# A change to a kernel

A Trainium2 kernel in raw Bass. Each change is traced through the code before it is run; then its result is given, and at the end why.

## The inputs

From the reference program:

~~~python
kernel_name = 'mk_audio_tower_d1_tok_aud1d512_r4_4b5a0a'
~~~

The reference program's inputs, by name, type and shape:

~~~text
x: float32 [16, 120000]
L0_attn_basis: float32 [128, 128]
L0_attn_q_coeffs: float32 [128, 128]
L0_attn_k_coeffs: float32 [128, 128]
L0_attn_v_coeffs: float32 [128, 128]
L0_attn_o_coeffs: float32 [128, 128]
L0_attn_decay_logit: float32 []
L0_attn_out_scale: float32 []
L0_ffn_gate_w: float32 [8, 128]
L0_ffn_biases: float32 [8]
L0_ffn_w1: float32 [8, 128, 256]
L0_ffn_w3: float32 [8, 128, 256]
L0_ffn_w2: float32 [8, 256, 128]
L0_ffn_sw1: float32 [128, 256]
L0_ffn_sw3: float32 [128, 256]
L0_ffn_sw2: float32 [256, 128]
~~~

## The kernel

This version passes the check below. Parts that the changes do not touch are left out, as marked.

~~~python
from contextlib import ExitStack
import numpy as np
import concourse.bass as bass
from concourse import mybir
F32 = mybir.dt.float32
BF16 = mybir.dt.bfloat16
I32 = mybir.dt.int32
U32 = mybir.dt.uint32
ALU = mybir.AluOpType
ACT = mybir.ActivationFunctionType
AX = mybir.AxisListType
B = 16
SAMPLES = 120000
C = 128
FRAMES = 939
L = 120
TILES = 8
HT = TILES // 2
HTOK = HT * L
PTOK = TILES * L
REST = FRAMES - (TILES - 1) * L
CHUNKS = PTOK + 1
HID = 256
HC = HID // C
EW = 2 * HID + HC * C
E = 8
BITS = 7
EPS = 1e-5
TOP = 2
P = 128
ROW = C + 4
# ... lines 32 to 41 left out
def positive(n):
    return not isinstance(n, int) or n > 0
def cap(n, top):
    return min(n, top) if isinstance(n, int) else n
def audio_tower(nc, x_t, w_tok, basis_t, qc_t, kc_t, vc_t, oc_t, decay_logit, out_scale, gate_t,
                biases, experts, sw1, sw3, sw2, exp_bits, causal, ident, before, pad_idx, pad_dst,
                region, fill_base, tile_no, routed, results, out):
    with ExitStack() as ctx:
        def sb(name, shape, dt=F32):
            return ctx.enter_context(nc.sbuf_tensor(name, shape, dt))
# ... lines 52 to 56 left out
        gate_s = sb("gate_s", [C, E])
        bias_s = sb("bias_s", [C, E])
        experts_s = sb("experts_s", [C, E * EW])
        sw1_s = sb("sw1_s", [C, HID])
        sw3_s = sb("sw3_s", [C, HID])
        sw2_s = sb("sw2_s", [C, HC, C])
        ident_s = sb("ident_s", [C, C])
        scal = sb("scal", [C, 2])
        powers = sb("powers", [C, BITS + 1])
        decay_rev = sb("decay_rev", [C, C])
        decay_len = sb("decay_len", [C, 1])
        causal_s = sb("causal_s", [L, L + 1])
        factor = sb("factor", [L, L + 1])
        mask = sb("mask", [L, L + 1])
        half_neg = sb("half_neg", [L, TILES])
# ... lines 72 to 74 left out
        pad_idx_s = sb("pad_idx_s", [L, TILES * TOP])
# ... lines 76 to 79 left out
        resid = sb("resid", [L, B, TILES * C])
        x_in = [sb(f"x_in{u}", [C, CHUNKS]) for u in range(2)]
        xn = [sb(f"xn{u}", [L, TILES, C]) for u in range(2)]
        xn_dec = [sb(f"xn_dec{u}", [L, TILES, C]) for u in range(2)]
        xn_t = [sb(f"xn_t{u}", [C, PTOK]) for u in range(2)]
        q_t = [sb(f"q_t{u}", [C, PTOK]) for u in range(2)]
        q_dec = [sb(f"q_dec{u}", [C, PTOK]) for u in range(2)]
        prob = [sb(f"prob{u}", [L, PTOK]) for u in range(2)]
        state = [sb(f"state{u}", [C, TILES, C]) for u in range(2)]
        ret_t = sb("ret_t", [C, PTOK])
        xn2 = [sb(f"xn2{u}", [L, TILES, C]) for u in range(2)]
        xn2_t = sb("xn2_t", [C, PTOK])
        stats = sb("stats", [L, TILES, 6])
        mv1 = sb("mv1", [L, TILES, 2])
        mv2 = sb("mv2", [L, TILES, 2])
        ve1 = sb("ve1", [L, TILES])
        ve2 = sb("ve2", [L, TILES])
        rstd1 = sb("rstd1", [L, TILES])
        rstd2 = sb("rstd2", [L, TILES])
        raw = sb("raw", [L, TILES, E])
        biased = sb("biased", [L, TILES, E])
        top_raw = sb("top_raw", [L, TILES, 8])
        top_biased = sb("top_biased", [L, TILES, 8])
        top_idx = sb("top_idx", [L, TILES, 8], U32)
        idx_f = sb("idx_f", [L, TILES * TOP])
        iota_e = sb("iota_e", [L, E])
        chosen = sb("chosen", [L, TILES, TOP, E], BF16)
        assigned = sb("assigned", [L, TILES, E], BF16)
# ... lines 108 to 113 left out
        rows = [sb(f"rows{u}", [L, TOP, TILES, ROW]) for u in range(2)]
        top_val = sb("top_val", [L, B, TILES * TOP])
# ... lines 116 to 123 left out
        gated = sb("gated", [C, HTOK])
        hid = [sb(f"hid{u}", [C, HC, HTOK]) for u in range(2)]
# ... lines 126 to 139 left out
        ps = [ctx.enter_context(nc.psum_tensor(f"bank{i}", [C, 512], F32)) for i in range(8)]
        P_H, P_TR, P_QR, P_G, P_O, P_A1, P_A3, P_S = ps
# ... lines 142 to 146 left out
        passed_dve, passed_pool = sem("passed_dve"), sem("passed_pool")
        half_set, iota_set = sem("half_set"), sem("iota_set")
        x_loaded = [sem(f"x_loaded{u}") for u in range(2)]
        h_psum, h_saved = sem("h_psum"), sem("h_saved")
        stat_done, mean_done, ve1_done, rstd1_ready = sem("stat_done"), sem("mean_done"), sem("ve1_done"), sem("rstd1_ready")
        xn_ready, xn_dec_ready = sem("xn_ready"), sem("xn_dec_ready")
        xn_t_psum, xn_t_ready = sem("xn_t_psum"), sem("xn_t_ready")
        q_psum, q_ready, q_dec_ready = sem("q_psum"), sem("q_ready"), sem("q_dec_ready")
        g_psum, state_step = sem("g_psum"), sem("state_step")
        s_psum, prob_ready = sem("s_psum"), sem("prob_ready")
        r_psum, ret_ready = sem("r_psum"), sem("ret_ready")
        o_psum, h2_ready = sem("o_psum"), sem("h2_ready")
        stat2_done, mean2_done, ve2_done, rstd2_ready = sem("stat2_done"), sem("mean2_done"), sem("ve2_done"), sem("rstd2_ready")
        xn2_ready = sem("xn2_ready")
        xn2_t_psum, xn2_t_ready = sem("xn2_t_psum"), sem("xn2_t_ready")
        gate_psum, gate_saved = sem("gate_psum"), sem("gate_saved")
        route_step, idx_ready, place_step = sem("route_step"), sem("idx_ready"), sem("place_step")
        a1_psum, a3_psum, gated_ready, hid_ready = sem("a1_psum"), sem("a3_psum"), sem("gated_ready"), sem("hid_ready")
        y_psum, y_added = sem("y_psum"), sem("y_added")
        xn2_copied, ids_ready = sem("xn2_copied"), sem("ids_ready")
        chosen_ready, place_psum, place_read, dst_ready = sem("chosen_ready"), sem("place_psum"), sem("place_read"), sem("dst_ready")
        rows_zeroed, filler_ready = sem("rows_zeroed"), sem("filler_ready")
        rows_sent = [sem(f"rows_sent{u}") for u in range(2)]
# ... lines 170 to 179 left out
        HALVES = (1, 0)
        LOADS = 23
        block = ctx.enter_context(nc.Block())
        def stages(it, pair, u):
            def stage(lag):
                n = it - lag
                if isinstance(n, int) and not 0 <= n < B:
                    return None
                return n, (u - lag) % 2, pair + (u - lag) // 2
            return [stage(lag) for lag in range(5)]
# ... lines 190 to 272 left out
        def _(pool):
# ... lines 274 to 280 left out
            for u in range(2):
                nc.gpsimd.memset(rows[u][:], 0.0).then_inc(rows_zeroed, 1)
            pool.wait_ge(rows_zeroed, 3)
            nc.gpsimd.iota(filler[:, C:C + 1].bitcast(I32), [[0, 1]], base=NOWHERE, channel_multiplier=0).then_inc(filler_ready, 1)
            for u in range(2):
                nc.gpsimd.iota(rows[u][:, :, :, C:C + 1].rearrange("p k j o -> p k (j o)").bitcast(I32),
                               [[B * PTOK, TOP], [L, TILES]], base=(u - 2) * PTOK, channel_multiplier=1).then_inc(filler_ready, 1)
            pool.wait_ge(half_set, 1)
# ... lines 289 to 307 stand in the diff
                    pool.sem_inc(passed_pool, 1)
                    nc.gpsimd.tensor_scalar(ve1[:], mv1[:, :, 1], EPS, None, ALU.add).then_inc(ve1_done, 1)
# ... lines 310 to 325 stand in the diff
            for e in range(E):
                nc.gpsimd.indirect_dma_start(routed, bass.IndirectOffsetOnAxis(fill_dst[:, e:e + 1], 0), filler[:], None,
                                             bounds_check=ROWS - 1, oob_is_err=False).then_inc(filler_sent, 16)
            def slot_step(it, turn, n):
                s4 = slots(it, turn, n)[3]
                if s4:
                    t, v, used = s4
                    pool.wait_ge(ye_saved, t + 1)
                    pool.sem_inc(passed_pool, 1)
# ... lines 335 to 339 left out
        def _(act):
# ... lines 341 to 349 left out
            def step(it, pair, u):
                s1, s2, s3, s4, _ = stages(it, pair, u)
# ... lines 352 to 354 left out
                def save_xn_t(b, v, used, o):
                    hf = HALVES[o]
                    act.wait_ge(xn_t_psum, 2 * b + o + 1)
                    if positive(2 * b - 2):
                        act.wait_ge(s_psum, 2 * b - 2)
                    nc.scalar.copy(xn_t[v][:, hf * HTOK:(hf + 1) * HTOK], P_TR[:, 0:HTOK]).then_inc(xn_t_ready, 1)
                def save_ret(b, o):
                    hf = HALVES[o]
                    act.wait_ge(r_psum, 2 * b + o + 1)
                    if positive(2 * b):
                        act.wait_ge(o_psum, 2 * b)
                    nc.scalar.copy(ret_t[:, hf * HTOK:(hf + 1) * HTOK], P_QR[:, 0:HTOK]).then_inc(ret_ready, 1)
                def save_q(b, v, used, o):
                    hf = HALVES[o]
                    act.wait_ge(q_psum, 2 * b + o + 1)
# ... lines 370 to 415 stand in the diff
            def slot_step(it, turn, n):
                s1, s2, s3, _ = slots(it, turn, n)
                if s1:
                    t, v, used = s1
                    act.wait_ge(xg_t_psum, t + 1)
                    if positive(t - 1):
                        act.wait_ge(a_psum, t - 1)
                    nc.scalar.copy(xg_t[v % 2], P_T[v % 2][:, 0:P]).then_inc(xg_t_ready, 1)
                if s2:
                    t, v, used = s2
# ... lines 426 to 429 left out
                if s3:
                    t, v, used = s3
# ... lines 432 to 444 left out
        def _(dve):
# ... lines 446 to 462 left out
            for n in range(BITS):
# ... lines 464 to 466 left out
                nc.vector.scalar_tensor_tensor(out=factor[:], in0=bits_s[:, n, :], scalar=powers[0:L, n:n + 1],
                                               in1=factor[:], op0=ALU.mult, op1=ALU.max).then_inc(mask_step, 1)
                dve.wait_ge(mask_step, m + 2)
                last = nc.vector.tensor_tensor(mask[:], mask[:], factor[:], ALU.mult)
                last.then_inc(mask_step, 1)
                m += 3
            dve.wait_ge(mask_step, m)
            dve.wait_ge(pw_step, nstep + 1)
            nc.vector.tensor_scalar(factor[:, 0:1], mask[:, 0:1], 1.0, None, ALU.mult).then_inc(consts_ready, 1)
            dve.wait_ge(iota_set, 4)
            dve.wait_ge(filler_ready, 3)
            nc.vector.tensor_copy(before_s[:], before_f[:]).then_inc(consts_ready, 1)
            def means(b, src, done, aggregated, mv, count):
                dve.sem_inc(passed_dve, 1)
                for t in range(TILES):
                    last = nc.vector.bn_stats(stats[:, t, :], src[:, t * C:(t + 1) * C])
                last.then_inc(done, 1)
                dve.wait_ge(done, count + 1)
                dve.sem_inc(passed_dve, 1)
                for t in range(TILES):
# ... lines 487 to 605 stand in the diff
                    nc.vector.tensor_reduce(assigned_sum[:], assigned[:].rearrange("p j e -> p e j"), AX.X, ALU.add).then_inc(place_step, 1)
                    dve.wait_ge(place_step, 4 * b + 1)
                    dve.wait_ge(place_read, b + 1)
                    nc.vector.tensor_tensor(taken[:], taken[:], assigned_sum[:], ALU.add).then_inc(place_step, 1)
                    nc.vector.tensor_tensor(chosen_place[:].rearrange("p (j k) e -> p j k e", k=TOP), chosen[:],
                                            place[:].unsqueeze(2).to_broadcast([L, TILES, TOP, E]), ALU.mult).then_inc(place_step, 1)
                    dve.wait_ge(place_step, 4 * b + 3)
                    nc.vector.tensor_reduce(place_sum[:], chosen_place[:], AX.X, ALU.add).then_inc(place_step, 1)
                    if positive(used):
                        dve.wait_ge(rows_sent[z], 16 * TOP * TILES * used)
                    dve.wait_ge(place_step, 4 * b + 4)
# ... lines 617 to 622 stand in the diff
            nc.vector.tensor_scalar(count_i[:], P_O[0:1, 0:E], P - 1.0, None, ALU.add).then_inc(table_step, 1)
            dve.wait_ge(table_step, 1)
            nc.vector.tensor_scalar(tiles_i[:], count_i[:], 7, None, ALU.logical_shift_right).then_inc(table_step, 1)
            dve.wait_ge(table_step, 2)
            nc.vector.tensor_copy(tiles_f[:], tiles_i[:]).then_inc(table_step, 1)
            dve.wait_ge(table_step, 3)
            nc.vector.tensor_tensor_scan(tiles_end[:], ones_e[:], tiles_f[:], 0.0, ALU.mult, ALU.add).then_inc(table_step, 1)
            dve.wait_ge(table_step, 4)
            dve.wait_ge(xn_dec_ready, B)
# ... lines 632 to 671 left out
            def add_back(b, u, used):
                dve.wait_ge(y_loaded[u], 64 * used + 64)
                for k in range(TOP):
                    if k:
                        dve.wait_ge(first_added, b + 1)
                    for t in range(TILES):
                        n = L if t < TILES - 1 else REST
                        part = resid[0:n, b, t * C:(t + 1) * C]
# ... lines 680 to 687 left out
        def _(pe):
# ... lines 689 to 691 left out
            for n in range(4):
                last = nc.tensor.matmul(P_H[:, n * C:(n + 1) * C], coef[:, n + 1, :], coef[:, 0, :], start=True, stop=True)
            last.then_inc(proj_psum, 1)
            pe.wait_ge(proj_saved, 1)
            nc.tensor.matmul(P_TR[:, 0:C], proj_t[:, 0, :], proj_t[:, 1, :], start=True, stop=True)
            nc.tensor.matmul(P_TR[:, C:2 * C], proj_t[:, 2, :], proj_t[:, 3, :], start=True, stop=True).then_inc(fold_psum, 1)
            pe.wait_ge(fold_saved, 2)
            def step(it, pair, u):
                s1, s2, s3, s4, _ = stages(it, pair, u)
# ... lines 701 to 706 stand in the diff
                        m = (HT * o + j) * L
                        nc.tensor.matmul(P_H[0:L, j * C:(j + 1) * C], x_in[u][:, m:m + L], w_tok_s[:, 0, :], start=True, stop=False)
                        last = nc.tensor.matmul(P_H[0:L, j * C:(j + 1) * C], x_in[u][:, m + 1:m + 1 + L], w_tok_s[:, 1, :], start=False, stop=True)
                    last.then_inc(h_psum, 1)
                def turn(b, v, used, o):
                    if o == 0:
# ... lines 713 to 720 stand in the diff
                def retrieve(b, w, used, o):
                    if o == 0:
                        pe.wait_ge(prob_ready, 2 * b + 2)
                        pe.wait_ge(state_step, 7 * b + 7)
                        pe.wait_ge(q_dec_ready, 2 * b + 2)
                        pe.wait_ge(q_ready, 2 * b + 2)
                    if positive(2 * b + o):
                        pe.wait_ge(ret_ready, 2 * b + o)
                    for j in range(HT):
                        c = HT * HALVES[o] + j
                        tok = slice(c * L, (c + 1) * L)
                        dst = P_QR[:, j * L:(j + 1) * L]
                        last = nc.tensor.matmul(dst, xn[w][:, c, :], prob[w][:, tok], start=True, stop=(c == TILES - 1))
                        if c < TILES - 1:
                            last = nc.tensor.matmul(dst, state[w][:, c, :], q_dec[w][:, tok], start=False, stop=True)
                    last.then_inc(r_psum, 1)
                def queries(b, v, used, o):
                    pe.wait_ge(xn_t_ready, 2 * b + o + 1)
                    if positive(2 * b + o):
                        pe.wait_ge(q_ready, 2 * b + o)
                    if positive(2 * b):
                        pe.wait_ge(ret_ready, 2 * b)
                    cols = slice(HALVES[o] * HTOK, (HALVES[o] + 1) * HTOK)
                    nc.tensor.matmul(P_QR[:, 0:HTOK], wqk[:], xn_t[v][:, cols], start=True, stop=True).then_inc(q_psum, 1)
                def project(b, o):
                    pe.wait_ge(ret_ready, 2 * b + o + 1)
                    if positive(2 * b + o):
                        pe.wait_ge(h2_ready, 2 * b + o)
                    if positive(b - 1):
                        pe.wait_ge(place_read, b - 1)
                    for j in range(HT):
                        c = HT * HALVES[o] + j
                        last = nc.tensor.matmul(P_O[0:L, j * C:(j + 1) * C], ret_t[:, c * L:(c + 1) * L], wvo[:], start=True, stop=True)
                    last.then_inc(o_psum, 1)
# ... lines 755 to 760 stand in the diff
                        last = nc.tensor.matmul(P_G[:, n * C:(n + 1) * C], xn_dec[v][:, c, :], xn[v][:, c, :], start=True, stop=True)
                    last.then_inc(g_psum, 1)
                def scores(b, v, used, o):
                    pe.wait_ge(q_ready, 2 * b + o + 1)
                    if positive(2 * b + o):
                        pe.wait_ge(prob_ready, 2 * b + o)
                    for j in range(HT):
                        c = HT * HALVES[o] + j
# ... lines 769 to 840 stand in the diff
                    nc.tensor.matmul(P_O[0:L, 0:TILES * E], ones_s[:, 0:L], taken[:].unsqueeze(1).to_broadcast([L, TILES, E]), start=False, stop=False)
                    for j in range(TILES - 1):
                        last = nc.tensor.matmul(P_O[0:L, (j + 1) * E:TILES * E], ones_s[:, 0:L],
# ... lines 844 to 849 stand in the diff
            nc.tensor.matmul(P_O[:, 0:E], ones_s[:], taken[:], start=True, stop=True).then_inc(count_psum, 1)
            pe.wait_ge(table_ready, 1)
            expert = []
            def slot_step(it, turn, n):
                s1, s2, s3, s4 = slots(it, turn, n)
                if n % 4 == 0:
                    expert[:] = table_entries(mybir.EngineType.PE, slot_w, it, 8, (E - 1) * EW)
                if s1:
                    t, v, used = s1
                    pe.wait_ge(xg_loaded[v], 16 * used + 16)
                    nc.tensor.transpose(P_T[v % 2][:, 0:P], xg[v][:, 0:C], ident_s[:]).then_inc(xg_t_psum, 1)
                if s2:
                    t, v, used = s2
                    pe.wait_ge(xg_t_ready, t + 1)
                    nc.tensor.matmul(P_A[v % 2][:], xg_t[v % 2], experts_s[:, bass.ds(expert[n % 4 + 3], 2 * HID)], start=True, stop=True).then_inc(a_psum, 1)
                if s3:
                    t, v, used = s3
# ... lines 867 to 870 left out
                if s4:
                    t, v, used = s4
# ... lines 873 to 934 left out
~~~

## The check

Each version is built for the chip and then run in the instruction-level simulator with its race detector on. The run must end, and the outputs must be finite and agree with the reference within bounds. A version can fail by a data race, a semaphore race, a deadlock, NaN or inf, wrong values, a read of memory that it has not written, or a refusal by the build. The simulator fills memory that was never written with NaN and refuses most reads of bytes that still belong to an earlier tile.

## Change 1, to the kernel above

~~~diff
--- before.py
+++ after.py
@@ -289,19 +289,26 @@
             pool.wait_ge(consts_ready, 1)
             def step(it, pair, u):
                 s1, _, s3, _, s5 = stages(it, pair, u)
-                def send_rows(b, v, used, part):
-                    if part == 0:
-                        pool.wait_ge(dst_ready, b + 1)
-                        pool.wait_ge(xn2_copied, 2 * b + 2)
-                        pool.wait_ge(ids_ready, b + 1)
-                        pool.sem_inc(passed_pool, 1)
-                    for n in (range(0, 6), range(6, 11), range(11, 16))[part]:
+                def send_rows(b, v, used, slices):
+                    for n in slices:
                         j, k = n // TOP, n % TOP
                         nc.gpsimd.indirect_dma_start(routed, bass.IndirectOffsetOnAxis(dst[v][:, n:n + 1], 0),
                                                      rows[v][:, k, j, :], None, bounds_check=ROWS - 1,
                                                      oob_is_err=False).then_inc(rows_sent[v], 16)
                 if s5:
-                    send_rows(*s5, 0)
+                    b = s5[0]
+                    pool.wait_ge(dst_ready, b + 1)
+                    pool.wait_ge(xn2_copied, 2 * b + 2)
+                    pool.wait_ge(ids_ready, b + 1)
+                    pool.sem_inc(passed_pool, 1)
+                    send_rows(*s5, range(14))
+                if s3:
+                    b = s3[0]
+                    pool.wait_ge(mean2_done, b + 1)
+                    pool.sem_inc(passed_pool, 1)
+                    nc.gpsimd.tensor_scalar(ve2[:], mv2[:, :, 1], EPS, None, ALU.add).then_inc(ve2_done, 1)
+                    pool.wait_ge(ve2_done, b + 1)
+                    nc.gpsimd.tensor_tensor(rstd2[:], ve2[:], half_neg[:], ALU.pow).then_inc(rstd2_ready, 1)
                 if s1:
                     b = s1[0]
                     pool.wait_ge(mean_done, b + 1)
@@ -310,16 +317,7 @@
                     pool.wait_ge(ve1_done, b + 1)
                     nc.gpsimd.tensor_tensor(rstd1[:], ve1[:], half_neg[:], ALU.pow).then_inc(rstd1_ready, 1)
                 if s5:
-                    send_rows(*s5, 1)
-                if s3:
-                    b = s3[0]
-                    pool.wait_ge(mean2_done, b + 1)
-                    pool.sem_inc(passed_pool, 1)
-                    nc.gpsimd.tensor_scalar(ve2[:], mv2[:, :, 1], EPS, None, ALU.add).then_inc(ve2_done, 1)
-                    pool.wait_ge(ve2_done, b + 1)
-                    nc.gpsimd.tensor_tensor(rstd2[:], ve2[:], half_neg[:], ALU.pow).then_inc(rstd2_ready, 1)
-                if s5:
-                    send_rows(*s5, 2)
+                    send_rows(*s5, range(14, TOP * TILES))
             steps(pool, step)
             pool.wait_ge(filler_ready, 3)
             pool.wait_ge(fill_dst_ready, 1)
@@ -370,46 +368,58 @@
                     if positive(2 * b - 2):
                         act.wait_ge(q_dec_ready, 2 * b - 2)
                     nc.scalar.copy(q_t[v][:, hf * HTOK:(hf + 1) * HTOK], P_QR[:, 0:HTOK]).then_inc(q_ready, 1)
+                def save_xn2_t(b, z, used, o):
+                    hf = HALVES[o]
+                    act.wait_ge(xn2_t_psum, 2 * b + o + 1)
+                    if positive(b):
+                        act.wait_ge(a3_psum, 2 * HC * b)
+                        act.wait_ge(gate_psum, b)
+                    nc.scalar.copy(xn2_t[:, hf * HTOK:(hf + 1) * HTOK], P_TR[:, 0:HTOK]).then_inc(xn2_t_ready, 1)
+                def gates(b, n):
+                    act.wait_ge(a1_psum, 2 * HC * b + n + 1)
+                    if positive(2 * HC * b + n):
+                        act.wait_ge(hid_ready, 2 * HC * b + n)
+                    nc.scalar.activation(gated[:], P_A1[:, 0:HTOK], ACT.Silu).then_inc(gated_ready, 1)
+                def fill_rows(b, z, used, k):
+                    if k == 0:
+                        act.wait_ge(xn2_ready, b + 1)
+                        if positive(used):
+                            act.wait_ge(rows_sent[z], 16 * TOP * TILES * used)
+                    nc.scalar.copy(rows[z][:, k, :, 0:C], xn2[z][:]).then_inc(xn2_copied, 1)
+                if s4:
+                    save_xn2_t(*s4, 0)
+                if s3:
+                    save_ret(s3[0], 0)
+                if s4:
+                    save_xn2_t(*s4, 1)
                 if s1:
                     save_h(s1[0], 0)
                 if s2:
                     save_xn_t(*s2, 0)
-                if s3:
-                    save_ret(s3[0], 0)
+                if s4:
+                    gates(s4[0], 0)
+                if s3:
+                    save_ret(s3[0], 1)
+                if s2:
+                    save_xn_t(*s2, 1)
+                if s4:
+                    gates(s4[0], 1)
+                    fill_rows(*s4, 0)
+                if s2:
+                    save_q(*s2, 0)
                 if s1:
                     save_h(s1[0], 1)
                 if s2:
-                    save_xn_t(*s2, 1)
-                if s3:
-                    save_ret(s3[0], 1)
-                if s2:
-                    save_q(*s2, 0)
                     save_q(*s2, 1)
-                if s1:
-                    b = s1[0]
+                    b, v, _ = s2
                     act.wait_ge(xn_ready, b + 1)
                     if positive(2 * b - 2):
                         act.wait_ge(g_psum, 2 * b - 2)
-                    nc.scalar.activation(xn_dec[u][:], xn[u][:], ACT.Copy, scale=mask[:, 0:1]).then_inc(xn_dec_ready, 1)
-                if s4:
-                    b, z, used = s4
-                    for o in range(2):
-                        hf = HALVES[o]
-                        act.wait_ge(xn2_t_psum, 2 * b + o + 1)
-                        if positive(b):
-                            act.wait_ge(y_psum, 2 * b)
-                            act.wait_ge(gate_psum, b)
-                        nc.scalar.copy(xn2_t[:, hf * HTOK:(hf + 1) * HTOK], P_TR[:, 0:HTOK]).then_inc(xn2_t_ready, 1)
-                    for n in range(2 * HC):
-                        act.wait_ge(a1_psum, 2 * HC * b + n + 1)
-                        if positive(2 * HC * b + n):
-                            act.wait_ge(hid_ready, 2 * HC * b + n)
-                        nc.scalar.activation(gated[:], P_A1[:, 0:HTOK], ACT.Silu).then_inc(gated_ready, 1)
-                    act.wait_ge(xn2_ready, b + 1)
-                    if positive(used):
-                        act.wait_ge(rows_sent[z], 16 * TOP * TILES * used)
-                    for k in range(TOP):
-                        nc.scalar.copy(rows[z][:, k, :, 0:C], xn2[z][:]).then_inc(xn2_copied, 1)
+                    nc.scalar.activation(xn_dec[v][:], xn[v][:], ACT.Copy, scale=mask[:, 0:1]).then_inc(xn_dec_ready, 1)
+                if s4:
+                    fill_rows(*s4, 1)
+                    gates(s4[0], 2)
+                    gates(s4[0], 3)
             steps(act, step)
             act.wait_ge(route_step, 4 * B)
             nc.scalar.activation(top_val[:], top_val[:], ACT.Sigmoid).then_inc(share_sig, 1)
@@ -487,119 +497,50 @@
                     last = nc.vector.bn_aggr(mv[:, t, :], stats[:, t, :])
                 last.then_inc(aggregated, 1)
             def step(it, pair, u):
-                s1, s2, s3, s4, _ = stages(it, pair, u)
-                if s1:
-                    b = s1[0]
-                    dve.wait_ge(h_saved, 2 * b + 2)
-                    if positive(b):
-                        dve.wait_ge(rstd1_ready, b)
-                    means(b, resid[:, b, :], stat_done, mean_done, mv1, b)
-                for o in range(2):
+                s1, s2, s3, s4, s5 = stages(it, pair, u)
+                def hidden(b, n):
+                    o, hc = n // HC, n % HC
+                    g = 2 * HC * b + n
+                    dve.wait_ge(gated_ready, g + 1)
+                    dve.wait_ge(a3_psum, g + 1)
+                    if positive(2 * b + o - 1):
+                        dve.wait_ge(y_psum, 2 * b + o - 1)
+                    nc.vector.tensor_tensor(hid[o][:, hc, :], gated[:], P_A3[:, 0:HTOK], ALU.mult).then_inc(hid_ready, 1)
+                def add_half(b, o, bank, made, added):
                     hf = HALVES[o]
-                    if s2:
-                        b, v, _ = s2
-                        cols = slice(hf * HTOK, (hf + 1) * HTOK)
-                        dve.wait_ge(q_ready, 2 * b + o + 1)
-                        if positive(2 * b - 2):
-                            dve.wait_ge(r_psum, 2 * b - 2)
-                        nc.vector.tensor_tensor(q_dec[v][:, cols].rearrange("p (j t) -> p j t", t=L),
-                                                q_t[v][:, cols].rearrange("p (j t) -> p j t", t=L),
-                                                decay_rev[:, C - L:C].unsqueeze(1).to_broadcast([C, HT, L]),
-                                                ALU.mult).then_inc(q_dec_ready, 1)
-                    if s3:
-                        b, w, _ = s3
-                        dve.wait_ge(o_psum, 2 * b + o + 1)
-                        part = resid[:, b, hf * 512:(hf + 1) * 512]
-                        nc.vector.tensor_tensor(part, P_O[0:L, :], part, ALU.add).then_inc(h2_ready, 1)
-                if s3:
-                    b, w, _ = s3
-                    dve.wait_ge(h2_ready, 2 * b + 2)
-                    means(b, resid[:, b, :], stat2_done, mean2_done, mv2, b)
-                if s2:
-                    b, v, _ = s2
+                    dve.wait_ge(made, 2 * b + o + 1)
+                    part = resid[:, b, hf * 512:(hf + 1) * 512]
+                    nc.vector.tensor_tensor(part, bank[0:L, :], part, ALU.add).then_inc(added, 1)
+                def decay_queries(b, v, o):
+                    cols = slice(HALVES[o] * HTOK, (HALVES[o] + 1) * HTOK)
+                    dve.wait_ge(q_ready, 2 * b + o + 1)
                     if positive(2 * b - 2):
                         dve.wait_ge(r_psum, 2 * b - 2)
-                    for o in range(2):
-                        hf = HALVES[o]
-                        dve.wait_ge(g_psum, 2 * b + o + 1)
-                        for n, c in enumerate((7, 6, 5, 4) if hf else (3, 2, 1)):
-                            part = P_G[:, n * C:(n + 1) * C]
-                            if c == TILES - 1:
-                                nc.vector.tensor_copy(state[v][:, c - 1, :], part).then_inc(state_step, 1)
-                            else:
-                                dve.wait_ge(state_step, 7 * b + (7 - c))
-                                nc.vector.scalar_tensor_tensor(out=state[v][:, c - 1, :], in0=state[v][:, c, :],
-                                                               scalar=decay_len[:, 0:1], in1=part,
-                                                               op0=ALU.mult, op1=ALU.add).then_inc(state_step, 1)
-                        dve.wait_ge(s_psum, 2 * b + o + 1)
-                        cols = slice(hf * HTOK, (hf + 1) * HTOK)
-                        nc.vector.tensor_tensor(prob[v][:, cols].rearrange("p (j t) -> p j t", t=L),
-                                                P_S[0:L, 0:HTOK].rearrange("p (j t) -> p j t", t=L),
-                                                mask[:, 1:L + 1].unsqueeze(1).to_broadcast([L, HT, L]),
-                                                ALU.mult).then_inc(prob_ready, 1)
-                if s1:
-                    b = s1[0]
-                    dve.wait_ge(rstd1_ready, b + 1)
-                    if positive(2 * b - 2):
-                        dve.wait_ge(r_psum, 2 * b - 2)
-                    if positive(b - 1):
-                        dve.wait_ge(xn_dec_ready, b - 1)
-                    for t in range(TILES):
-                        last = nc.vector.tensor_scalar(xn[u][:, t, :], resid[:, b, t * C:(t + 1) * C],
-                                                       mv1[:, t, 0:1], rstd1[:, t:t + 1], ALU.subtract, ALU.mult)
-                    last.then_inc(xn_ready, 1)
-                if s3:
-                    b, w, _ = s3
-                    dve.wait_ge(rstd2_ready, b + 1)
-                    if positive(2 * b - 2):
-                        dve.wait_ge(xn2_t_psum, 2 * b - 2)
-                        dve.wait_ge(xn2_copied, 2 * b - 2)
-                    for t in range(TILES):
-                        last = nc.vector.tensor_scalar(xn2[w][:, t, :], resid[:, b, t * C:(t + 1) * C],
-                                                       mv2[:, t, 0:1], rstd2[:, t:t + 1], ALU.subtract, ALU.mult)
-                    last.then_inc(xn2_ready, 1)
-                if s4:
-                    b, z, used = s4
-                    dve.wait_ge(gate_psum, b + 1)
-                    nc.vector.tensor_copy(raw[:].rearrange("p j e -> p (j e)"), P_O[0:L, 0:TILES * E]).then_inc(route_step, 1)
-                    nc.vector.tensor_tensor(biased[:], P_O[0:L, 0:TILES * E].rearrange("p (j e) -> p j e", e=E),
-                                            bias_s[0:L, :].unsqueeze(1).to_broadcast([L, TILES, E]), ALU.add).then_inc(gate_saved, 1)
-                    dve.wait_ge(route_step, 4 * b + 1)
-                    dve.wait_ge(gate_saved, b + 1)
-                    dve.sem_inc(passed_dve, 1)
-                    for t in range(TILES):
-                        nc.vector.max(top_biased[:, t, :], biased[:, t, :])
-                        last = nc.vector.max(top_raw[:, t, :], raw[:, t, :])
-                    last.then_inc(route_step, 1)
-                    dve.wait_ge(route_step, 4 * b + 2)
-                    dve.sem_inc(passed_dve, 1)
-                    for t in range(TILES):
-                        last = nc.vector.max_index(top_idx[:, t, :], top_biased[:, t, :], biased[:, t, :])
-                    last.then_inc(route_step, 1)
-                    nc.vector.tensor_copy(top_val[:, b, :].rearrange("p (j k) -> p j k", k=TOP), top_raw[:, :, 0:TOP]).then_inc(route_step, 1)
-                    dve.wait_ge(route_step, 4 * b + 4)
-                    nc.vector.tensor_tensor(idx_f[:].rearrange("p (j k) -> p j k", k=TOP), top_idx[:, :, 0:TOP],
-                                            pad_idx_s[:].rearrange("p (j k) -> p j k", k=TOP), ALU.add).then_inc(idx_ready, 1)
-                    dve.wait_ge(idx_ready, b + 1)
-                    nc.vector.tensor_tensor(chosen[:].rearrange("p j k e -> p (j k) e"),
-                                            iota_e[:].unsqueeze(1).to_broadcast([L, TILES * TOP, E]),
-                                            idx_f[:].unsqueeze(2).to_broadcast([L, TILES * TOP, E]), ALU.is_equal).then_inc(chosen_ready, 1)
-                    dve.wait_ge(chosen_ready, 2 * b + 1)
-                    nc.vector.tensor_tensor(assigned[:], chosen[:, :, 0, :], chosen[:, :, 1, :], ALU.add).then_inc(chosen_ready, 1)
-                    n = 0
-                    for o in range(2):
-                        hf = HALVES[o]
-                        for hc in range(HC):
-                            g = 2 * HC * b + n
-                            dve.wait_ge(gated_ready, g + 1)
-                            dve.wait_ge(a3_psum, g + 1)
-                            if positive(2 * b + o - 1):
-                                dve.wait_ge(y_psum, 2 * b + o - 1)
-                            nc.vector.tensor_tensor(hid[o][:, hc, :], gated[:], P_A3[:, 0:HTOK], ALU.mult).then_inc(hid_ready, 1)
-                            n += 1
-                        dve.wait_ge(y_psum, 2 * b + o + 1)
-                        part = resid[:, b, hf * 512:(hf + 1) * 512]
-                        nc.vector.tensor_tensor(part, P_O[0:L, :], part, ALU.add).then_inc(y_added, 1)
+                    nc.vector.tensor_tensor(q_dec[v][:, cols].rearrange("p (j t) -> p j t", t=L),
+                                            q_t[v][:, cols].rearrange("p (j t) -> p j t", t=L),
+                                            decay_rev[:, C - L:C].unsqueeze(1).to_broadcast([C, HT, L]),
+                                            ALU.mult).then_inc(q_dec_ready, 1)
+                def mask_scores(b, v, o):
+                    cols = slice(HALVES[o] * HTOK, (HALVES[o] + 1) * HTOK)
+                    dve.wait_ge(s_psum, 2 * b + o + 1)
+                    nc.vector.tensor_tensor(prob[v][:, cols].rearrange("p (j t) -> p j t", t=L),
+                                            P_S[0:L, 0:HTOK].rearrange("p (j t) -> p j t", t=L),
+                                            mask[:, 1:L + 1].unsqueeze(1).to_broadcast([L, HT, L]),
+                                            ALU.mult).then_inc(prob_ready, 1)
+                def states(b, v, o):
+                    dve.wait_ge(g_psum, 2 * b + o + 1)
+                    for n, c in enumerate((3, 2, 1) if o else (7, 6, 5, 4)):
+                        part = P_G[:, n * C:(n + 1) * C]
+                        if c == TILES - 1:
+                            nc.vector.tensor_copy(state[v][:, c - 1, :], part).then_inc(state_step, 1)
+                        else:
+                            dve.wait_ge(state_step, 7 * b + (7 - c))
+                            nc.vector.scalar_tensor_tensor(out=state[v][:, c - 1, :], in0=state[v][:, c, :],
+                                                           scalar=decay_len[:, 0:1], in1=part,
+                                                           op0=ALU.mult, op1=ALU.add).then_inc(state_step, 1)
+                if s5:
+                    b, z, used = s5
+                    add_half(b, 1, P_H, y_psum, y_added)
                     dve.wait_ge(place_psum, b + 1)
                     nc.vector.tensor_tensor(place[:], P_O[0:L, 0:TILES * E].rearrange("p (j e) -> p j e", e=E),
                                             region_s[:].unsqueeze(1).to_broadcast([L, TILES, E]), ALU.add).then_inc(place_read, 1)
@@ -617,6 +558,89 @@
                     nc.vector.tensor_tensor(dst[z][:], place_sum[:], pad_dst_s[:], ALU.add).then_inc(dst_ready, 1)
                     ids = rows[z][:, :, :, C:C + 1].rearrange("p k j o -> p k (j o)").bitcast(I32)
                     nc.vector.tensor_scalar(ids, ids, 2.0 * PTOK, None, ALU.add).then_inc(ids_ready, 1)
+                if s2:
+                    b, v, _ = s2
+                    dve.wait_ge(rstd1_ready, b + 1)
+                    if positive(2 * b - 2):
+                        dve.wait_ge(r_psum, 2 * b - 2)
+                    if positive(b - 1):
+                        dve.wait_ge(xn_dec_ready, b - 1)
+                    for t in range(TILES):
+                        last = nc.vector.tensor_scalar(xn[v][:, t, :], resid[:, b, t * C:(t + 1) * C],
+                                                       mv1[:, t, 0:1], rstd1[:, t:t + 1], ALU.subtract, ALU.mult)
+                    last.then_inc(xn_ready, 1)
+                if s4:
+                    b = s4[0]
+                    dve.wait_ge(gate_psum, b + 1)
+                    nc.vector.tensor_copy(raw[:].rearrange("p j e -> p (j e)"), P_G[0:L, 0:TILES * E]).then_inc(route_step, 1)
+                    nc.vector.tensor_tensor(biased[:], P_G[0:L, 0:TILES * E].rearrange("p (j e) -> p j e", e=E),
+                                            bias_s[0:L, :].unsqueeze(1).to_broadcast([L, TILES, E]), ALU.add).then_inc(gate_saved, 1)
+                    dve.wait_ge(route_step, 4 * b + 1)
+                    dve.wait_ge(gate_saved, b + 1)
+                    dve.sem_inc(passed_dve, 1)
+                    for t in range(TILES):
+                        nc.vector.max(top_biased[:, t, :], biased[:, t, :])
+                        last = nc.vector.max(top_raw[:, t, :], raw[:, t, :])
+                    last.then_inc(route_step, 1)
+                    hidden(b, 0)
+                    dve.wait_ge(route_step, 4 * b + 2)
+                    dve.sem_inc(passed_dve, 1)
+                    for t in range(TILES):
+                        last = nc.vector.max_index(top_idx[:, t, :], top_biased[:, t, :], biased[:, t, :])
+                    last.then_inc(route_step, 1)
+                    nc.vector.tensor_copy(top_val[:, b, :].rearrange("p (j k) -> p j k", k=TOP), top_raw[:, :, 0:TOP]).then_inc(route_step, 1)
+                    dve.wait_ge(route_step, 4 * b + 4)
+                    nc.vector.tensor_tensor(idx_f[:].rearrange("p (j k) -> p j k", k=TOP), top_idx[:, :, 0:TOP],
+                                            pad_idx_s[:].rearrange("p (j k) -> p j k", k=TOP), ALU.add).then_inc(idx_ready, 1)
+                    dve.wait_ge(idx_ready, b + 1)
+                    nc.vector.tensor_tensor(chosen[:].rearrange("p j k e -> p (j k) e"),
+                                            iota_e[:].unsqueeze(1).to_broadcast([L, TILES * TOP, E]),
+                                            idx_f[:].unsqueeze(2).to_broadcast([L, TILES * TOP, E]), ALU.is_equal).then_inc(chosen_ready, 1)
+                    dve.wait_ge(chosen_ready, 2 * b + 1)
+                    nc.vector.tensor_tensor(assigned[:], chosen[:, :, 0, :], chosen[:, :, 1, :], ALU.add).then_inc(chosen_ready, 1)
+                if s3:
+                    add_half(s3[0], 0, P_O, o_psum, h2_ready)
+                if s4:
+                    hidden(s4[0], 1)
+                if s3:
+                    b = s3[0]
+                    add_half(b, 1, P_O, o_psum, h2_ready)
+                    dve.wait_ge(h2_ready, 2 * b + 2)
+                    if positive(b):
+                        dve.wait_ge(rstd2_ready, b)
+                    means(b, resid[:, b, :], stat2_done, mean2_done, mv2, b)
+                if s2:
+                    decay_queries(s2[0], s2[1], 0)
+                    mask_scores(s2[0], s2[1], 0)
+                if s1:
+                    b = s1[0]
+                    dve.wait_ge(h_saved, 2 * b + 2)
+                    if positive(b):
+                        dve.wait_ge(rstd1_ready, b)
+                    means(b, resid[:, b, :], stat_done, mean_done, mv1, b)
+                if s4:
+                    add_half(s4[0], 0, P_H, y_psum, y_added)
+                if s2:
+                    states(s2[0], s2[1], 0)
+                if s4:
+                    hidden(s4[0], 2)
+                if s2:
+                    mask_scores(s2[0], s2[1], 1)
+                    decay_queries(s2[0], s2[1], 1)
+                if s3:
+                    b, w, _ = s3
+                    dve.wait_ge(rstd2_ready, b + 1)
+                    if positive(2 * b - 2):
+                        dve.wait_ge(xn2_t_psum, 2 * b - 2)
+                        dve.wait_ge(xn2_copied, 2 * b - 2)
+                    for t in range(TILES):
+                        last = nc.vector.tensor_scalar(xn2[w][:, t, :], resid[:, b, t * C:(t + 1) * C],
+                                                       mv2[:, t, 0:1], rstd2[:, t:t + 1], ALU.subtract, ALU.mult)
+                    last.then_inc(xn2_ready, 1)
+                if s4:
+                    hidden(s4[0], 3)
+                if s2:
+                    states(s2[0], s2[1], 1)
             steps(dve, step)
             dve.wait_ge(count_psum, 1)
             nc.vector.tensor_tensor(fill_dst[:], P_O[:, 0:E], fill_base_s[:], ALU.add).then_inc(fill_dst_ready, 1)
@@ -701,6 +725,8 @@
                 def tokens(b, o):
                     if o == 0:
                         pe.wait_ge(x_loaded[u], 16 * pair + 16)
+                    if positive(2 * b - 6) and o == 0:
+                        pe.wait_ge(y_added, 2 * b - 6)
                     if positive(2 * b + o):
                         pe.wait_ge(h_saved, 2 * b + o)
                     for j in range(HT):
@@ -713,8 +739,8 @@
                         pe.wait_ge(xn_ready, b + 1)
                     if positive(2 * b + o):
                         pe.wait_ge(xn_t_ready, 2 * b + o)
-                    if positive(2 * b - 4):
-                        pe.wait_ge(xn2_t_ready, 2 * b - 4)
+                    if positive(2 * b - 2):
+                        pe.wait_ge(xn2_t_ready, 2 * b - 2)
                     for j in range(HT):
                         last = nc.tensor.transpose(P_TR[:, j * L:(j + 1) * L], xn[v][:, HT * HALVES[o] + j, :], ident_s[0:L, 0:L])
                     last.then_inc(xn_t_psum, 1)
@@ -755,6 +781,8 @@
                 def keys(b, v, used, o):
                     if o == 0:
                         pe.wait_ge(xn_dec_ready, b + 1)
+                        if positive(b - 1):
+                            pe.wait_ge(gate_saved, b - 1)
                     if positive(7 * b + 4 * o):
                         pe.wait_ge(state_step, 7 * b + 4 * o)
                     for n, c in enumerate((3, 2, 1) if o else (7, 6, 5, 4)):
@@ -769,72 +797,46 @@
                         tok = slice(c * L, (c + 1) * L)
                         last = nc.tensor.matmul(P_S[0:L, j * L:(j + 1) * L], xn_t[v][:, tok], q_t[v][:, tok], start=True, stop=True)
                     last.then_inc(s_psum, 1)
-                if s1:
-                    tokens(s1[0], 0)
-                if s2:
-                    turn(*s2, 0)
-                if s3:
-                    retrieve(*s3, 0)
-                if s1:
-                    tokens(s1[0], 1)
-                if s2:
-                    turn(*s2, 1)
-                if s3:
-                    retrieve(*s3, 1)
-                if s2:
-                    queries(*s2, 0)
-                if s3:
-                    project(s3[0], 0)
-                if s2:
-                    queries(*s2, 1)
-                if s3:
-                    project(s3[0], 1)
-                if s2:
-                    keys(*s2, 0)
-                    scores(*s2, 0)
-                    keys(*s2, 1)
-                    scores(*s2, 1)
-                if s4:
-                    b, z, _ = s4
-                    for o in range(2):
-                        if o == 0:
-                            pe.wait_ge(xn2_ready, b + 1)
-                        if positive(2 * b + o):
-                            pe.wait_ge(xn2_t_ready, 2 * b + o)
-                        pe.wait_ge(xn_t_ready, cap(2 * b + 6, 2 * B))
-                        for j in range(HT):
-                            last = nc.tensor.transpose(P_TR[:, j * L:(j + 1) * L], xn2[z][:, HT * HALVES[o] + j, :], ident_s[0:L, 0:L])
-                        last.then_inc(xn2_t_psum, 1)
+                def turn2(b, z, used, o):
+                    if o == 0:
+                        pe.wait_ge(xn2_ready, b + 1)
+                        pe.wait_ge(xn_t_ready, cap(2 * b + 4, 2 * B))
+                    if positive(2 * b + o):
+                        pe.wait_ge(xn2_t_ready, 2 * b + o)
+                    for j in range(HT):
+                        last = nc.tensor.transpose(P_TR[:, j * L:(j + 1) * L], xn2[z][:, HT * HALVES[o] + j, :], ident_s[0:L, 0:L])
+                    last.then_inc(xn2_t_psum, 1)
+                def gate(b):
                     pe.wait_ge(xn2_t_ready, 2 * b + 2)
+                    pe.wait_ge(state_step, cap(7 * b + 14, 7 * B))
+                    if positive(b):
+                        pe.wait_ge(gate_saved, b)
+                    for c in range(TILES):
+                        last = nc.tensor.matmul(P_G[0:L, c * E:(c + 1) * E], xn2_t[:, c * L:(c + 1) * L], gate_s[:], start=True, stop=True)
+                    last.then_inc(gate_psum, 1)
+                def expand(b, n):
+                    o, hc = n // HC, n % HC
+                    cols = slice(HALVES[o] * HTOK, (HALVES[o] + 1) * HTOK)
+                    g = 2 * HC * b + n
+                    if positive(g):
+                        pe.wait_ge(gated_ready, g)
+                    nc.tensor.matmul(P_A1[:, 0:HTOK], sw1_s[:, hc * C:(hc + 1) * C], xn2_t[:, cols], start=True, stop=True).then_inc(a1_psum, 1)
+                    if positive(g):
+                        pe.wait_ge(hid_ready, g)
+                    nc.tensor.matmul(P_A3[:, 0:HTOK], sw3_s[:, hc * C:(hc + 1) * C], xn2_t[:, cols], start=True, stop=True).then_inc(a3_psum, 1)
+                def contract(b, o):
+                    pe.wait_ge(hid_ready, 2 * HC * b + HC * (o + 1))
+                    pe.wait_ge(h_saved, cap(2 * b + 8, 2 * B))
+                    if positive(2 * b + o):
+                        pe.wait_ge(y_added, 2 * b + o)
+                    for j in range(HT):
+                        for hc in range(HC):
+                            last = nc.tensor.matmul(P_H[0:L, j * C:(j + 1) * C], hid[o][:, hc, j * L:(j + 1) * L], sw2_s[:, hc, :],
+                                                    start=(hc == 0), stop=(hc == HC - 1))
+                    last.then_inc(y_psum, 1)
+                def places(b):
+                    pe.wait_ge(chosen_ready, 2 * b + 2)
                     pe.wait_ge(h2_ready, cap(2 * b + 4, 2 * B))
-                    if positive(b):
-                        pe.wait_ge(place_read, b)
-                    for c in range(TILES):
-                        last = nc.tensor.matmul(P_O[0:L, c * E:(c + 1) * E], xn2_t[:, c * L:(c + 1) * L], gate_s[:], start=True, stop=True)
-                    last.then_inc(gate_psum, 1)
-                    n = 0
-                    for o in range(2):
-                        cols = slice(HALVES[o] * HTOK, (HALVES[o] + 1) * HTOK)
-                        for hc in range(HC):
-                            g = 2 * HC * b + n
-                            if positive(g):
-                                pe.wait_ge(gated_ready, g)
-                            nc.tensor.matmul(P_A1[:, 0:HTOK], sw1_s[:, hc * C:(hc + 1) * C], xn2_t[:, cols], start=True, stop=True).then_inc(a1_psum, 1)
-                            if positive(g):
-                                pe.wait_ge(hid_ready, g)
-                            nc.tensor.matmul(P_A3[:, 0:HTOK], sw3_s[:, hc * C:(hc + 1) * C], xn2_t[:, cols], start=True, stop=True).then_inc(a3_psum, 1)
-                            n += 1
-                        pe.wait_ge(hid_ready, 2 * HC * b + n)
-                        pe.wait_ge(gate_saved, b + 1)
-                        if positive(2 * b + o):
-                            pe.wait_ge(y_added, 2 * b + o)
-                        for j in range(HT):
-                            for hc in range(HC):
-                                last = nc.tensor.matmul(P_O[0:L, j * C:(j + 1) * C], hid[o][:, hc, j * L:(j + 1) * L], sw2_s[:, hc, :],
-                                                        start=(hc == 0), stop=(hc == HC - 1))
-                        last.then_inc(y_psum, 1)
-                    pe.wait_ge(chosen_ready, 2 * b + 2)
-                    pe.wait_ge(y_added, 2 * b + 2)
                     if positive(b):
                         pe.wait_ge(place_step, 4 * b)
                     nc.tensor.matmul(P_O[0:L, 0:TILES * E], before_s[:], assigned[:].rearrange("p j e -> p (j e)"), start=True, stop=False)
@@ -844,6 +846,52 @@
                                                 assigned[:, j:j + 1, :].to_broadcast([L, TILES - 1 - j, E]),
                                                 start=False, stop=(j == TILES - 2))
                     last.then_inc(place_psum, 1)
+                if s4:
+                    turn2(*s4, 0)
+                if s3:
+                    retrieve(*s3, 0)
+                if s4:
+                    turn2(*s4, 1)
+                if s1:
+                    tokens(s1[0], 0)
+                if s4:
+                    gate(s4[0])
+                if s2:
+                    turn(*s2, 0)
+                if s4:
+                    expand(s4[0], 0)
+                if s3:
+                    retrieve(*s3, 1)
+                if s2:
+                    turn(*s2, 1)
+                if s3:
+                    project(s3[0], 0)
+                if s4:
+                    expand(s4[0], 1)
+                if s2:
+                    queries(*s2, 0)
+                if s3:
+                    project(s3[0], 1)
+                if s1:
+                    tokens(s1[0], 1)
+                if s2:
+                    queries(*s2, 1)
+                    scores(*s2, 0)
+                if s4:
+                    contract(s4[0], 0)
+                if s2:
+                    keys(*s2, 0)
+                if s4:
+                    expand(s4[0], 2)
+                if s2:
+                    scores(*s2, 1)
+                if s4:
+                    expand(s4[0], 3)
+                if s2:
+                    keys(*s2, 1)
+                if s4:
+                    places(s4[0])
+                    contract(s4[0], 1)
             steps(pe, step)
             pe.wait_ge(place_step, 4 * B)
             pe.wait_ge(place_read, B)
~~~

### Trace

1. Hunks in order.
- Pool: `send_rows` now sends slices 0 to 13, then rstd2 (s3), rstd1 (s1), then slices 14 and 15. Touches `dst`, `rows`, `ve1`, `ve2`, `rstd1`, `rstd2`.
- Act: work split into helpers and interleaved. `save_xn2_t` waits on `a3_psum` instead of `y_psum`; `xn_dec` moves from s1 to s2 with index `v`.
- DVE, first hunk: helpers; place and `dst` work moves from s4 to s5, with `add_half(b, 1, P_H, ...)` in front. The `r_psum` wait before the state chain is removed.
- DVE, second hunk: `xn` moves to s2, gate scores come from `P_G`, y halves from `P_H`, new `rstd2_ready` wait.
- PE: `tokens` gains a `y_added` wait, `turn` waits `xn2_t_ready` 2b-2, `keys` waits `gate_saved`; gate goes to `P_G`, `contract` to `P_H`, `places` stays on `P_O`; new order.

2. Notation. At iteration `it`: s1 b=it, s2 b=it-1, s3 b=it-2, s4 b=it-3, s5 b=it-4.

3. `P_H` is now shared by `tokens` and `contract`. PE order: tokens(it,0), tokens(it,1), contract(it-3,0), contract(it-3,1). Does each writer wait for the last reader?
- `contract` waits `h_saved` 2b+8 = 2it+2, both saves of this iteration, capped at 32 for b≥12.
- contract(b,1) waits `y_added` 2b+1, the read of half 0.
- tokens(b,0) follows contract(b-4,1). `y_added` counts 2 per batch, so that read brings the count to 2(b-4)+2 = 2b-6. At b=4 it is 2, at b=15 it is 24. The line `pe.wait_ge(y_added, 2 * b - 6)` matches.

4. `P_G` is shared by `gate` and `keys`. gate(b) at it=b+3 follows keys(b+1,1); the states of b+1 end at 7(b+2) = 7b+14, the value waited for. keys(b,0) follows gate(b-2), needing `gate_saved` b-1, as written. The `raw` copy increments `route_step`, not `gate_saved`, but is issued before the `biased` add on the same queue; the Trainium skill page "PSUM — Partial Sum Buffer" gives that queue as strict FIFO, an issue order. This one is noted as a small residual.

5. `P_TR`. turn2(b,0) follows turn(b+1,1): `xn_t_ready` 2b+4 is right. turn(b,0) follows turn2(b-2,1): 2b-2 is right. turn2(b,1) waits `xn2_t_ready` 2b+1.

6. `P_O`. `places(b)` waits `h2_ready` 2b+4, both halves of project(b+1). project(b) follows places(b-2), whose read gives `place_read` b-1; the unchanged wait holds, and DVE raises it in s5 at the top of the same iteration.

7. `xn2_t`. `save_xn2_t` waits `a3_psum` 4b and `gate_psum` b. The skill page "TensorE: Matmul & The Clock Gate" states that matmuls end in program order, so the `a1` reads are covered. `expand(b,0)` follows `gate(b)`, which waits `xn2_t_ready` 2b+2.

8. Removed `r_psum` wait before the state chain. The s2 `xn` block earlier in the same DVE iteration carries `dve.wait_ge(r_psum, 2 * b - 2)`, so `state[v]` and `prob[v]` are still held behind retrieve(b-2).

9. Deadlock over a middle trip, it=6 (s1=6, s2=5, s3=4, s4=3, s5=2).
- PE turn2 and retrieve(4,0) need only the previous iteration. tokens(6,0) needs `y_added` 6 from the first DVE instruction, which needs `y_psum` 6 from the last PE block of it=5.
- turn(5,0) needs `xn_ready` 6, which needs `rstd1_ready` 6, made by pool in it=5. Pool s5 of it=5 waits for `dst_ready` 2, `ids_ready` 2 (DVE top of it=5) and `xn2_copied` 4 (it=4).
- PE expand(3,1) needs `hid_ready` 13; hidden(3,0) precedes add_half(4,0) on DVE. hidden(3,1) follows add_half(4,0), which needs project(4,0), issued before expand(3,1).
- contract(3,0) needs `h_saved` 14; act reaches save_h(6,1) after gates 1, fill_rows 0 and save_q 0; gates 1 and save_q 0 are fed by earlier PE work. fill_rows waits `xn2_ready` 4 and `rows_sent`, raised in it=5.
- keys(5,0) needs `xn_dec`, after save_q(5,1), fed by queries(5,1) earlier. DVE states(5,0) precedes hidden(3,2); PE keys precedes expand 2. scores(5,1) needs `prob_ready` 11, made before. keys(5,1) needs `state_step` 39 from states(5,0).
- DVE `xn2` waits `rstd2_ready` 5; pool needs `mean2_done` 5, raised earlier on DVE.
No cycle appears, provided `steps` runs to it=B+3; those lines are left out.

10. `mv1`, `rstd1`: `xn`(b) now reads them one iteration late. means(b+1) writes `mv1` later on DVE in that iteration, after several semaphore waits on its own work. Pool writes `rstd1` for b+1 after `mean_done` b+2, which comes after. Ordered.

11. `stats` is one buffer used by both `means` calls. Does the `bn_stats` write wait for the previous `bn_aggr` read?
- s1 means(b): the previous user is s3 means(b-2) in the same iteration, signalling `mean2_done`. DVE waits between: `q_ready`, `r_psum`, `s_psum`, `h_saved` 2b+2, `rstd1_ready` b. None descends from `mean2_done` b-1: `rstd1_ready` b comes from pool's previous iteration; pool puts s3 before s1, so `rstd1_ready` b implies only `mean2_done` b-2, the earlier batch.
- In the old order s1 means came first, then s3 means after `dve.wait_ge(h2_ready, 2 * b + 2)`, a wait on a later DVE instruction's completion. The new s1 means has no wait on any own-engine increment since the s3 `bn_aggr`. Only `dve.sem_inc(passed_dve, 1)` stands in front, and nothing waits on it in the printed lines.
- PE path: `s_psum` 2b'+1 comes from scores, waiting on `prob_ready` of the previous iteration; `h_saved` from tokens(.,1). Neither follows DVE work issued after that `bn_aggr`. The intervening `decay_queries` and `mask_scores` are only queue neighbours.
- This is a same-engine write after read. The skill page "VectorE: DVE Perf Modes" measures staleness for read after write only and notes one intervening op removes it; two ops intervene here. First at it=2.

12. Other write-after-read cases in moved DVE code. `chosen` and `assigned` (b) are written in s4 after s5's `place_step` 4(b-1)+4 wait and `place_psum` b: ordered. `taken` is updated after `place_read` b+1; `places(b)` waits `place_step` 4b, raised at the top of the same iteration. `ids` in `rows[z]` is written after `rows_sent[z]`. `resid` half 0 add in s4 follows `xn2`(b) via `y_psum`.

13. Final section: `add_back` and `top_val` depend on lines left out; the last `y_added` comes before `place_step` 64 on DVE. `P_O` count matmul waits `place_read` 16.

14. Weighing. All cross-engine counts match, and no wait cycle was found. The riskiest new accesses are `tokens` and `contract` sharing `P_H`, closed by `y_added` 2b-6 and `h_saved` 2b+8. The open item is `stats` in step 11, ordered by the in-order DVE queue with two instructions between; a possible race report, not a certain one. The forecast is a pass, with a data race as the main alternative.

Verdict before the run: it passes the check (chance of passing: 62 in 100).

### Result

The version failed with a data race.

~~~text
RaceCondition: Single-core race (core 0)
WRITE(stats) without proper synchronization with prior op READ(stats) which is DVE instruction #109, but this WRITE is only synchronized with DVE instructions through #108.
Prior Instruction I-2354 : DVE BNStatsAggregate out=[dt.float32@mv2_set:[[16, 120], [1, 2]]] in=[dt.float32@stats_set:[[48, 120], [1, 6]]] 
Current Instruction I-2369 : DVE BNStats out=[dt.float32@stats_set:[[48, 120], [1, 6]]] in=[dt.float32@resid_set+2048:[[16384, 120], [1, 128]]] 
~~~

## Trying a fix

Step 11 found this: READ(stats), DVE instruction #109, is the last `bn_aggr` of s3's `means`, batch 0; the WRITE, at `resid_set+2048`, starts s1's `means`, batch 2. Coverage stops at #108, so s1 must wait for `mean2_done` at b-1.

~~~diff
--- before.py
+++ after.py
@@ -618,4 +618,6 @@
                     if positive(b):
                         dve.wait_ge(rstd1_ready, b)
+                    if positive(b - 1):
+                        dve.wait_ge(mean2_done, b - 1)
                     means(b, resid[:, b, :], stat_done, mean_done, mv1, b)
                 if s4:
~~~

s3 holds batch b-2, whose last `bn_aggr` raises `mean2_done` to b-1, earlier on DVE, so the wait covers the read and cannot block. The opposite handover is held by `rstd1_ready` in the s2 block. Counts for `P_H`, `P_G`, `P_TR`, `P_O`, `mv1` and `mv2` were recounted and hold. The remaining risk is a fault at a later iteration or in left-out lines that the early stop at batch 2 hid. Chance of passing: 85 in 100.

The patched version passed the check.

The run confirms that the added wait orders the s1 `bn_stats` behind s3's `bn_aggr` reads; the patched version was not run on a chip. The wait cures the fault and keeps the new order, but ties s1's `means` to the completion of s3's. The try's "is the last `bn_aggr`" is false: `mv2_set` carries no offset, so it is the first, t=0. "must wait" is too strong: a second `stats` buffer, one per call, would also do.

## Why change 1 failed

The rule behind the message: queue order on DVE does not count, and a write after a read on DVE needs an explicit drain, or a semaphore chain from that read or from a later compute instruction of the engine. In the original kernel, `dve.wait_ge(h2_ready, 2 * b + 2)` guarded the s3 call, and `dve.wait_ge(rstd2_ready, b + 1)` guarded the next s1 call.

Harm on a chip is not settled (not run). The Trainium skill page "VectorE: DVE Perf Modes" gives its measurement for a same-engine read after write; this pair is a write after a read, and seven more `bn_aggr` and two `tensor_tensor` intervene, so harm is unlikely.

The trace in hindsight. Step 11 found the pair and the trip. Step 14 went wrong: "ordered by the in-order DVE queue with two instructions between; a possible race report, not a certain one". It assumed that issue order satisfies the detector. A missing semaphore chain is missing on every schedule.

The printed code showed the convention. The added `dve.wait_ge(rstd2_ready, b)` and the existing `dve.wait_ge(rstd1_ready, b)` tie each `means` to its own earlier `bn_aggr`. In the s1 block, the second of these does not reach the other call's latest read.

Step 9's "PE turn2 and retrieve(4,0) need only the previous iteration" is false for turn2(3,1), which waits for `xn2_t_ready` 7, raised by act's save_xn2_t(3,0) in it=6; that copy needs only turn2(3,0) and earlier work, so no cycle follows.

Step 4's residual, the `raw` copy behind `gate_saved`, remains in the patched version. There the wait is on a later DVE instruction's completion, which the message's "through #108" suggests covers earlier ones.

To carry over. When a reordering changes which call of a helper follows which on one engine other than PE, check for each scratch buffer they share that the next write waits on a compute instruction's increment at or after the last read, or that an explicit drain stands between. Where neither exists, forecast a race report, whatever other instructions stand between.
